# A change to a kernel

A Trainium2 kernel in raw Bass. Each change is traced through the code before it is run; then its result is given, and at the end why.

## The inputs

From the reference program:

~~~python
kernel_name = 'mk_conv_preact_d2_conv_nhwc128_r4_1607e8'
~~~

The reference program's inputs, by name, type and shape:

~~~text
x: float32 [1, 96, 96, 32]
L0_conv_mask: float32 [1, 96, 96]
L0_conv_ln_gamma: float32 [32]
L0_conv_ln_beta: float32 [32]
L0_conv_w_bias: float32 [4, 32]
L0_conv_wq: float32 [4, 32, 32]
L0_conv_wk: float32 [4, 32, 32]
L0_conv_wv: float32 [4, 32, 32]
L0_conv_wg: float32 [4, 32, 32]
L0_conv_bg: float32 [4, 32]
L0_conv_wo: float32 [32, 128]
L0_conv_bo: float32 [32]
L1_conv_mask: float32 [1, 96, 96]
L1_conv_ln_in_w: float32 [32]
L1_conv_ln_in_b: float32 [32]
L1_conv_a_g_w: float32 [32, 32]
L1_conv_a_g_b: float32 [32]
L1_conv_a_p_w: float32 [32, 32]
L1_conv_a_p_b: float32 [32]
L1_conv_b_g_w: float32 [32, 32]
L1_conv_b_g_b: float32 [32]
L1_conv_b_p_w: float32 [32, 32]
L1_conv_b_p_b: float32 [32]
L1_conv_g_w: float32 [32, 32]
L1_conv_g_b: float32 [32]
L1_conv_ln_out_w: float32 [32]
L1_conv_ln_out_b: float32 [32]
L1_conv_z_w: float32 [32, 32]
L1_conv_z_b: float32 [32]
~~~

## The kernel

This version passes the check below. Parts that the changes do not touch are left out, as marked.

~~~python
from contextlib import ExitStack
import concourse.bass as bass
from concourse import mybir
N = 96
C = 32
H = 4
HD = H * C
COPIES = 4
P = 128
TOKENS = N * N
GROUP = 4
BLOCKS = N // GROUP
GN = GROUP * N
CHUNKS = 4
CB = BLOCKS // CHUNKS
BODY = 8
SLOTS = 4
GATES = 3
VALUES = 2
# ... lines 20 to 25 stand in the diff
EPS = 1e-5
INF = 1e9
def triangle_kernel(nc, x, mask0, gamma0, beta0, w_bias, wq, wk, wv, wg, bg, wo, bo,
                    mask1, ln_in_w, ln_in_b, a_g_w, a_g_b, a_p_w, a_p_b, b_g_w, b_g_b, b_p_w, b_p_b,
                    g_w, g_b, ln_out_w, ln_out_b, z_w, z_b, out):
# ... lines 31 to 36 left out
    with ctx:
        def sb(name, shape, dt=f32):
            return ctx.enter_context(nc.sbuf_tensor(name, shape, dt))
        def sem(name):
            return ctx.enter_context(nc.semaphore(name))
        maps = sb("maps", [N, 3, BLOCKS, GROUP, C])
        xt = maps[:, 0]
        res = sb("res", [N, BLOCKS, GROUP, C])
        work = maps[:, 1]
        square = maps[:, 2]
        gate_sb = sb("gate_sb", [N, BLOCKS, GROUP, C])
        x_stack = sb("x_stack", [P, GROUP, BLOCKS, N], f32r)
# ... lines 49 to 63 left out
        tri_in2 = sb("tri_in2", [C, C])
        wz_in = sb("wz_in", [C, C])
        bg_col = sb("bg_col", [HD, 1])
        bg_half = sb("bg_half", [HD, 1])
        bo_row = sb("bo_row", [N, C])
# ... lines 69 to 75 stand in the diff
        mask_parts = sb("mask_parts", [N, 2, H, N])
        mask1_t = sb("mask1_t", [N, N])
        w_all = sb("w_all", [P, 3 * HD + H + 6 + C])
        w_hi = sb("w_hi", [P, 3 * HD], f32r)
        wa_st = sb("wa_st", [P, HD], f32r)
# ... lines 81 to 101 stand in the diff
        bias_lo = sb("bias_lo", [P, 2, GROUP, H, N], f32r)
        neg_max = sb("neg_max", [N, BODY, H])
        den = sb("den", [N, BODY, H])
        rden = sb("rden", [N, BODY, H])
        probs = sb("probs", [N, SLOTS, H, N])
# ... lines 107 to 111 left out
        SHARED = max(3 * BLOCKS * N, 2 * C * N + BLOCKS * N)
        shared = sb("shared", [P, SHARED])
        x_t = shared[:, 0:BLOCKS * N].rearrange("p (b j) -> p b j", j=N)
        raw_t = x_t
        centered_t = shared[:, BLOCKS * N:2 * BLOCKS * N].rearrange("p (b j) -> p b j", j=N)
        squares_t = shared[:, 2 * BLOCKS * N:3 * BLOCKS * N].rearrange("p (b j) -> p b j", j=N)
        x_parts = shared[:, BLOCKS * N:3 * BLOCKS * N].rearrange("p (t b j) -> p t b j", t=2, j=N)
        ab = shared[0:N, 0:2 * C * N].rearrange("k (t h i) -> k t h i", t=2, h=C)
        zn_t = shared[:, 2 * C * N:2 * C * N + BLOCKS * N].rearrange("p (b j) -> p b j", j=N)
        tn_t = zn_t
# ... lines 122 to 129 left out
        z_const = free[0:N, 0:HD]
        z_centering = free[:, HD:2 * HD]
        z_scaled = free[:, 2 * HD:3 * HD]
        z_centered = free[:, 3 * HD:4 * HD]
        beta_wide = free[:, 4 * HD:4 * HD + N]
# ... lines 135 to 142 stand in the diff
        banks = [psum[:, n * BANK:(n + 1) * BANK] for n in range(8)]
        bank_ug = banks[0]
        bank_v = banks[1]
        bank_w = banks[7]
        bank_stat = banks[6]
        bank_t = banks[2]
        bank_o = banks[3]
        bank_s = banks[4:8]
        x_loaded = [sem(f"x_loaded{f}") for f in range(GROUP)]
        weights_loaded = sem("weights_loaded")
        weights2_loaded = sem("weights2_loaded")
# ... lines 154 to 156 left out
        consts_made = sem("consts_made")
# ... lines 158 to 164 left out
        prep2_copied = sem("prep2_copied")
# ... lines 166 to 179 left out
        centering_ready = sem("centering_ready")
        d_done = sem("d_done")
        d_squared = sem("d_squared")
        normed = sem("normed")
        centered = sem("centered")
# ... lines 185 to 191 stand in the diff
        z_prep_mm = sem("z_prep_mm")
        z_prep_copied = sem("z_prep_copied")
        gate_scaled = sem("gate_scaled")
        const_gated = sem("const_gated")
        root_inverted = sem("root_inverted")
# ... lines 197 to 208 left out
        u_lo = sem("u_lo")
        staged = [sem(f"staged{n}") for n in range(2)]
# ... lines 211 to 213 left out
        g_ready = sem("g_ready")
# ... lines 215 to 227 left out
        proj_done = sem("proj_done")
        gates_ready = sem("gates_ready")
        ab_ready = sem("ab_ready")
        tri_done = sem("tri_done")
        tri_copied = sem("tri_copied")
        tn_ready = sem("tn_ready")
        z_done = sem("z_done")
        out_ready = sem("out_ready")
        stored = sem("stored")
# ... lines 237 to 266 stand in the diff
        def raw_bank(q, layer):
# ... lines 268 to 285 stand in the diff
            at = slice(n * CB, (n + 1) * CB)
            return eng.tensor_tensor(tri_centered[:, at], tri_t[:, at],
                                     tok[:, 1, at].unsqueeze(2).to_broadcast([N, CB, C, GROUP]), ALU.subtract)
        def scale_gates(eng, q):
            at = slice(4 * q, 4 * q + 4)
            return eng.tensor_tensor(gate_sb[:, at], gate_sb[:, at],
                                     tok[:, 3, at].unsqueeze(3).to_broadcast([N, 4, GROUP, C]), ALU.mult)
        block = ctx.enter_context(nc.Block())
        @block.sync
        def _(sp):
            for f in range(GROUP):
                sp.dma_start(xt[:, :, f, :],
                             x[0, f * BLOCKS:(f + 1) * BLOCKS].rearrange("b j c -> j b c")).then_inc(x_loaded[f], 16)
            for n, v in enumerate(norm_rows):
                sp.dma_start(norm_in[n:n + 1, :], row(v)).then_inc(weights_loaded, 16)
            sp.dma_start(mask1_in[:, :], mask1[0]).then_inc(weights2_loaded, 16)
            sp.dma_start(tri_in2[:, :], b_p_w).then_inc(weights2_loaded, 16)
            sp.dma_start(wz_in[:, :], z_w).then_inc(weights2_loaded, 16)
# ... lines 304 to 315 stand in the diff
            sp.wait_ge(transposed, QUADS)
            sp.wait_ge(biased, CHUNKS)
            for t in range(2):
                sp.dma_start(mask_flat[t * GROUP:(t + 1) * GROUP],
                             mask_parts[:, t].rearrange("i h k -> i (h k)")).then_inc(mask_spread, 16)
            sp.wait_ge(bias_copied, QUADS)
            for h in range(H):
# ... lines 323 to 333 stand in the diff
                        sp.dma_start(
                            u_st[k * C:(k + 1) * C, p].bitcast(f32).rearrange("c h f k -> c h (f k)"),
                            u_split[:, p, t].bitcast(f32)).then_inc(staged[p], 16)
            def step_sp(r, m):
                if m % GROUP or not live(r, m + GROUP):
                    return
                g = group(r, m) + 1
                need(sp, scores_done, GROUP * (g - 1))
                stage(g, par(m + GROUP))
                if m == 0 and live(r, BODY + GROUP * (FIRST_STACK - 2)):
                    need(sp, stacked_more, 16 * COPIES * r)
                    stack(2 * r + FIRST_STACK, 2, stacked_more)
            sp.wait_ge(stacked, 16 * COPIES)
# ... lines 347 to 353 stand in the diff
                for f in range(GROUP):
                    sp.dma_start(out[0, f * BLOCKS:(f + 1) * BLOCKS][at].rearrange("b j c -> j b c"),
                                 square[:, at, f, :]).then_inc(stored, 16)
            sp.wait_ge(stored, 16 * STORES * GROUP)
        @block.gpsimd
        def _(pool):
# ... lines 360 to 366 left out
            for n, at in enumerate(zeros):
                pool.memset(at, 0.0).then_inc(zeroed, 1)
                pool.wait_ge(zeroed, n + 1)
            pool.wait_ge(weights_loaded, WEIGHT_DMAS)
            over_heads = mask_v[:, None, :].to_broadcast([N, H, N])
            pool.tensor_scalar(mask_v[:, :], mask_in[:, :], -1.0, INF, ALU.add, ALU.mult).then_inc(mask_split, 1)
# ... lines 373 to 379 left out
            for n in range(CHUNKS):
                rows = slice(n * CB, (n + 1) * CB)
                pool.tensor_tensor(res[:, rows], xt[:, rows], bo_row[:, None, None, :].to_broadcast([N, CB, GROUP, C]),
                                   ALU.add).then_inc(biased, 1)
            def normalise(r, m):
                if not live(r, m):
                    return
                pool.wait_ge(rden_ready, BODY * r + m + 1)
# ... lines 388 to 417 stand in the diff
        @block.scalar
        def _(act):
            act.dma_start(mask_in[:, :], mask0[0]).then_inc(weights_loaded, 16)
            act.dma_start(wq_in[:, :, :], wq.rearrange("h d c -> d h c")).then_inc(weights_loaded, 16)
            act.dma_start(wk_in[:, :, :], wk.rearrange("h d c -> d h c")).then_inc(weights_loaded, 16)
# ... lines 423 to 427 left out
            act.dma_start(bo_row[:, :], row(bo).to_broadcast([N, C])).then_inc(weights_loaded, 16)
            def raw_copy(q, layer):
                act.wait_ge(raw_transposed, QUADS * layer + q + 1)
                act.activation(raw_t[:, 4 * q:4 * q + 4].rearrange("p b j -> p (b j)"),
                               banks[raw_bank(q, layer)][:, 0:GN], ACT.Copy,
# ... lines 433 to 435 left out
            def norm_front(layer):
                for q in range(layer and RAW_EARLY, QUADS):
# ... lines 438 to 441 left out
                act.activation(squares_t, raw_t, ACT.Square, bias=stat[:, QUADS + 1:QUADS + 2],
                               accum_out=stat[:, QUADS + 2:QUADS + 3]).then_inc(chan_squared, 1)
# ... lines 444 to 446 left out
                act.activation(stat[:, QUADS + 4:QUADS + 5], stat[:, QUADS + 3:QUADS + 4],
                               ACT.Sqrt).then_inc(root_ready, 1)
                for q in range(QUADS):
                    act.wait_ge(d_done, QUADS * layer + q + 1)
                    act.activation(work[:, 4 * q:4 * q + 4].rearrange("j b f c -> j (b f c)"),
                                   banks[q][0:N, :], ACT.Square).then_inc(d_squared, 1)
# ... lines 453 to 460 left out
            def first_weights():
                act.wait_ge(weights_loaded, WEIGHT_DMAS)
                act.activation(wq_in[:, :, :], wq_in[:, :, :], ACT.Copy, scale=float(C) ** -0.5).then_inc(wq_scaled, 1)
                act.activation(w_wide[0:H], wb_in[:, :].unsqueeze(2).to_broadcast([H, C, GROUP]), ACT.Copy)
                act.activation(norm_wide[:, :, :], norm_in[:, :].unsqueeze(2).to_broadcast([6, C, GROUP]),
                               ACT.Copy).then_inc(widened, 1)
            def first_copies():
                act.wait_ge(prep_mm, 1)
                act.activation(w_all[:, :], bank_w[:, 0:W_ALL], ACT.Copy).then_inc(prep_copied, 1)
                act.wait_ge(weights2_loaded, WEIGHT2_DMAS)
                act.activation(w_wide2, wz_in[:, :].unsqueeze(2).to_broadcast([C, C, GROUP]),
                               ACT.Copy).then_inc(widened, 1)
            def second_diagonals(f):
# ... lines 474 to 476 left out
                if f == GROUP - 1:
                    act.activation(mask1_t[:, :], bank_w[0:N, C:C + N], ACT.Copy).then_inc(prep2_copied, 1)
# ... lines 479 to 484 left out
            act.activation(w_all[:, 0:PW + 2], bank_w[:, 0:PW + 2], ACT.Copy).then_inc(tri_stack_copied, 1)
            act.wait_ge(consts_made, CONSTS)
            act.wait_ge(prep_copied, 1)
            for f in range(GROUP):
                act.activation(wb_diag[:, :, f], w_all[:, 3 * HD:3 * HD + H], ACT.Copy, scale=members[:, f:f + 1])
            act.activation(gb[:, :], w_all[:, 3 * HD + H:3 * HD + H + 6], ACT.Copy).then_inc(scales_ready, 1)
            act.wait_ge(scales_ready, 1)
            for b in range(QUADS + BIAS_AFTER):
                if b < QUADS:
                    act.wait_ge(transposed, b + 1)
                    act.activation(x_t[:, 4 * b:4 * b + 4, :].rearrange("p b j -> p (b j)"), banks[6 + b % 2][:, 0:GN],
                                   ACT.Identity, scale=gb[:, 0:1], bias=gb[:, 1:2]).then_inc(x_t_ready, 1)
                if b >= BIAS_AFTER:
                    q = b - BIAS_AFTER
                    act.wait_ge(bias_mm, q + 1)
                    act.activation(bias_t[:, 4 * q:4 * q + 4, :].rearrange("p b j -> p (b j)"),
                                   banks[q][0:GROUP * H, 0:GN], ACT.Copy).then_inc(bias_copied, 1)
# ... lines 502 to 504 left out
            def step_act(r, m):
                if not live(r, m):
                    if BODY * r + m - N < RAW_EARLY:
                        raw_copy(BODY * r + m - N, 1)
                    return
                s = BODY * r + m
                act.wait_ge(max_ready, s + 1)
                need(act, t_done, s + 1 - SLOTS)
                for h in range(H):
                    e = act.activation(probs[:, m % SLOTS, h], bank_s[m % 4][0:N, h * N:(h + 1) * N],
                                       ACT.Exp, bias=neg_max[:, m, h:h + 1], accum_out=den[:, m, h:h + 1])
                e.then_inc(exp_done, 1)
                if m % GROUP == 3 and live(r, m + U_AHEAD * GROUP):
                    act.wait_ge(staged[par(m + GROUP)], 16 * STAGED * uses(r, m + GROUP))
# ... lines 519 to 521 left out
            def gate_of(g, p):
                act.wait_ge(g_done, g + 1)
                act.activation(g_sb[:, p].rearrange("p i q -> p (i q)"), bank_ug[:, 0:GN], ACT.Tanh,
                               scale=0.5, bias=bg_half[:, 0:1]).then_inc(g_ready, 1)
            high_part(0, 0)
            act.activation(bg_half[:, :], bg_col[:, :], ACT.Copy, scale=0.5)
            act.activation(wo_t[:, :], w_all[:, 3 * HD + H + 6:W_ALL], ACT.Copy, scale=0.5)
            high_part(1, 1)
            act.wait_ge(bias_ready, 1)
            act.activation(bias_lo[0:N, 1], bias_lo[0:N, 0, 0:1].bitcast(f32).to_broadcast([N, GROUP, H, N]),
# ... lines 532 to 538 stand in the diff
            def zn_copy(q):
                act.wait_ge(transposed, QUADS + q + 1)
                act.activation(zn_t[:, 4 * q:4 * q + 4, :].rearrange("p b j -> p (b j)"), banks[6 + q % 2][:, 0:GN],
# ... lines 542 to 557 stand in the diff
                               banks[4 + b % 4][0:N, 0:GN].rearrange("p (h f b) -> p h f b", h=GROUP, f=GROUP),
                               ACT.Copy).then_inc(tri_copied, 1)
            for q in range(QUADS):
                act.wait_ge(block_t, q + 1)
                act.activation(tn_t[:, 4 * q:4 * q + 4, :].rearrange("p b j -> p (b j)"), banks[q % 4][:, 0:GN],
# ... lines 563 to 574 left out
        def _(dve):
# ... lines 576 to 580 left out
            def split(dst, hi, src, lows):
                return dve.scalar_tensor_tensor(dst, hi.bitcast(f32), lows, src, ALU.mult, ALU.add)
            for k in range(COPIES):
                dve.memset(lo_w[k * C:(k + 1) * C, :], -1.0 if k >= COPIES // 2 else 0.0)
            link(dve.memset(ones_r[:, :].bitcast(f32), 0.0))
            link(dve.memset(tri_b[:, :].bitcast(f32), 0.0))
            link(dve.memset(ones_r[0:2, :].bitcast(f32), 1.0))
            dve.wait_ge(ident_made, 1)
            link(dve.tensor_copy(ident_r[:, :], ident[:, 0:N]))
            dve.tensor_reduce(members[:, :], ident[:, :].rearrange("p (c f) -> p f c", f=GROUP), AX.X,
                              ALU.add).then_inc(consts_made, 1)
            dve.tensor_reduce(per_member[:, :], ident[:, :].rearrange("p (f c) -> p f c", f=GROUP), AX.X, ALU.add)
            link(dve.tensor_reduce(per_channel[:, :], ident[:, :].rearrange("p (f c) -> p c f", f=GROUP), AX.X, ALU.add))
            link(dve.tensor_scalar(per_member[:, :], per_member[:, :], 1.0 / C, None, ALU.mult))
            dve.tensor_scalar(averaging[:, :, :], per_channel[:, None, :].to_broadcast([P, GROUP, C]), 1.0 / TOKENS,
# ... lines 596 to 602 stand in the diff
            def norm_front(src, layer):
                def by_channel(n):
                    return stat[:, QUADS + n:QUADS + n + 1]
                dve.wait_ge(raw_copied, QUADS * (layer + 1))
                dve.tensor_reduce(by_channel(0), stat[:, 0:QUADS], AX.X, ALU.add).then_inc(chan_total, 1)
                dve.wait_ge(chan_mm, 2 * layer + 1)
                dve.tensor_scalar(by_channel(1), bank_stat[:, 0:1], -1.0, None, ALU.mult).then_inc(mean_ready, 1)
# ... lines 610 to 615 left out
                dve.tensor_scalar(centering_r[:, :, :], centering[:, :, :], by_channel(5), None,
                                  ALU.mult).then_inc(centering_ready, 1)
# ... lines 618 to 621 left out
                for q in range(QUADS):
                    at = slice(4 * q, 4 * q + 4)
                    dve.wait_ge(d_squared, QUADS * layer + q + 1)
                    ins = dve.tensor_reduce(tok[:, 0, at], by_layer(work, layer)[:, at].rearrange("j b c f -> j b f c"),
# ... lines 626 to 628 left out
                for q in range(QUADS):
                    at = slice(4 * q, 4 * q + 4)
                    if layer:
                        dve.tensor_tensor(square[:, at],
                                          banks[q][0:N, :].rearrange("j (b f c) -> j b f c", c=C, f=GROUP),
                                          tok[:, 3, at].unsqueeze(3).to_broadcast([N, 4, GROUP, C]),
                                          ALU.mult).then_inc(normed, 1)
                    else:
                        dve.tensor_tensor(by_blocks(square)[:, at],
                                          banks[q][0:N, :].rearrange("j (b c f) -> j b c f", c=C, f=GROUP),
                                          tok[:, 3, at].unsqueeze(2).to_broadcast([N, 4, C, GROUP]),
                                          ALU.mult).then_inc(normed, 1)
            def inverse_root(before):
                dve.tensor_scalar(tok[:, 1], tok[:, 0], 1.0 / C, EPS, ALU.mult, ALU.add).then_inc(var_ready, 1)
                dve.wait_ge(root_ready, before + 1)
                link(dve.reciprocal(tok[:, 3], tok[:, 2]))
            def z_preparation():
                dve.scalar_tensor_tensor(z_centering.rearrange("p (c f) -> p c f", f=GROUP),
                                         members[:, None, :].to_broadcast([P, C, GROUP]), -1.0 / C,
                                         ident[:, :].rearrange("p (c f) -> p c f", f=GROUP), ALU.mult, ALU.add)
                dve.tensor_scalar(z_scaled, tri_z[:, :, :].rearrange("p f c -> p (f c)"), gb[:, 4:5], None, ALU.mult)
                dve.tensor_copy(beta_wide, gb[:, 5:6].to_broadcast([P, N])).then_inc(z_prepared, 1)
            def weight_stacks():
                dve.wait_ge(prep_copied, 1)
                link(dve.tensor_copy(w_hi[:, :], w_all[:, 0:3 * HD]))
                for n, dst in enumerate((wa_st, wv_st, wg_st)):
                    to = dst[:, :] if n else dst[:, :].rearrange("p (c h) -> p h c", h=H)
                    hi, w = (t[:, n * HD:(n + 1) * HD] for t in (w_hi, w_all))
# ... lines 657 to 659 left out
            def chunk(n):
                return slice(n * CB, (n + 1) * CB)
            def tri_deviations():
# ... lines 663 to 670 left out
                dve.tensor_scalar(tok[:, 1], tok[:, 3], 1.0 / C, None, ALU.mult).then_inc(tri_mean_ready, 1)
# ... lines 672 to 679 left out
                dve.tensor_scalar(tok[:, 1], tok[:, 0], 1.0 / C, EPS, ALU.mult, ALU.add).then_inc(var_ready, 1)
# ... lines 681 to 684 left out
            for b in range(QUADS):
                at = slice(4 * b, 4 * b + 4)
                dve.wait_ge(x_t_ready, b + 1)
                link(dve.tensor_copy(x_parts[:, 0, at, :].bitcast(f32r), x_t[:, at, :]))
                dve.tensor_tensor(x_parts[:, 1, at, :].bitcast(f32r), x_t[:, at, :], x_parts[:, 0, at, :],
                                  ALU.subtract).then_inc(parts_ready, 1)
            dve.wait_ge(weights2_loaded, WEIGHT2_DMAS)
            link(dve.tensor_copy(rows_hi[:, :], rows_in[:, :]))
            split(tri_b[0:2, :], rows_hi[:, :], rows_in[:, :], lo_row[:, 0:1]).then_inc(rows_split, 1)
            def low_part(g, p):
                dve.wait_ge(u_hi, g + 1)
                dve.tensor_tensor(u_split[:, p, 1], bank_ug[:, 0:GN], u_split[:, p, 0].bitcast(f32),
                                  ALU.subtract).then_inc(u_lo, 1)
# ... lines 698 to 705 left out
            dve.tensor_copy(bias_lo[0:N, 0, 1:GROUP],
                            bias_lo[0:N, 0, 0:1].bitcast(f32).to_broadcast([N, GROUP - 1, H, N])).then_inc(bias_ready, 1)
            def minus_max(r, m):
                dve.wait_ge(scores_done, BODY * r + m + 1)
                dve.tensor_reduce(neg_max[:, m % BODY, :],
                                  bank_s[m % 4][0:N, 0:H * N].rearrange("p (h k) -> p h k", h=H),
                                  AX.X, ALU.max, negate=True).then_inc(max_ready, 1)
            def step_dve(r, m):
                s = BODY * r + m
# ... lines 715 to 719 left out
                if n == 1 and live(r, m):
                    g = group(r, m)
                    dve.wait_ge(v_done, g + 1)
                    need(dve, pv_done, GROUP * g - GROUP)
                    dve.tensor_copy(v_sb[0:N, par(m)].rearrange("p i c -> p (i c)"),
                                    bank_v[0:N, :]).then_inc(v_ready, 1)
# ... lines 726 to 734 stand in the diff
                    need(dve, pv_done, s - T_BEHIND - 1)
                    dve.tensor_copy(probs_t[0:N, (m - T_BEHIND) % 2].rearrange("p h q -> p (h q)"),
                                    bank_t[0:N, 0:H * N]).then_inc(t_ready, 1)
                if live(r, m - 1):
                    dve.wait_ge(exp_done, s)
                    at = (m - 1) % BODY
                    dve.reciprocal(rden[:, at, :], den[:, at, :]).then_inc(rden_ready, 1)
                if n == 3 and live(r, m - GROUP):
                    g, p = group(r, m - GROUP), par(m - GROUP)
                    dve.wait_ge(pv_done, GROUP * g + GROUP)
                    dve.wait_ge(g_ready, g + 1)
                    dve.scalar_tensor_tensor(o_sb[:, p].rearrange("p i q -> p (i q)"),
# ... lines 747 to 761 stand in the diff
            for q in range(QUADS):
                at = slice(4 * q, 4 * q + 4)
                dve.wait_ge(z_done, q + 1)
                need(dve, gate_scaled, q)
                link(dve.tensor_tensor(square[:, at],
                                       z_bank(q)[0:N, :].rearrange("p (b f c) -> p b f c", f=GROUP, c=C),
                                       gate_sb[:, at], ALU.mult))
                dve.tensor_tensor(square[:, at], square[:, at], res[:, at], ALU.add).then_inc(out_ready, 1)
        @block.tensor
        def _(pe):
            pe.wait_ge(ident_made, 1)
            def fourfold(bank, at, w, moving):
                for k in range(COPIES):
                    mm = pe.matmul(bank[k * C:(k + 1) * C, at], w, moving, start=True, stop=True)
                return mm
            def wide(w):
                return w.rearrange("p c f -> p (c f)")
            def raw_transposes(src, q, layer):
                for n in range(4):
                    mm = pe.transpose(banks[raw_bank(q, layer)][:, n * N:(n + 1) * N],
                                      src[:, 4 * q + n].rearrange("j f c -> j (f c)"), ident[0:N, 0:N])
                mm.then_inc(raw_transposed, 1)
            def norm_front(src, layer):
                for q in range(layer and RAW_EARLY, QUADS):
# ... lines 786 to 788 left out
                pe.matmul(bank_stat[:, 0:1], mean, stat[:, QUADS:QUADS + 1], start=True, stop=True).then_inc(chan_mm, 1)
# ... lines 790 to 792 left out
                pe.matmul(bank_stat[:, 1:2], mean, stat[:, QUADS + 2:QUADS + 3],
# ... lines 794 to 797 left out
                for q in range(QUADS):
                    for n in range(4):
                        to = banks[q][0:N, n * HD:(n + 1) * HD]
                        if layer:
                            mm = pe.matmul(to.rearrange("j (f c) -> j f c", f=GROUP), centered_t[:, 4 * q + n, :],
                                           centering_r[:, :, :].rearrange("p c f -> p f c"), start=True, stop=True)
                        else:
                            mm = pe.matmul(to, centered_t[:, 4 * q + n, :],
                                           centering_r[:, :, :].rearrange("p c f -> p (c f)"), start=True, stop=True)
                    mm.then_inc(d_done, 1)
                if layer:
                    pe.wait_ge(z_prepared, 1)
# ... lines 810 to 816 stand in the diff
                need(pe, read, q - 1)
                if layer and q == 1:
                    pe.wait_ge(z_prep_copied, 1)
                for n in range(4):
                    src = (square[:, 4 * q + n].rearrange("p f c -> p (f c)") if layer else
                           by_blocks(square)[:, 4 * q + n].rearrange("p c f -> p (c f)"))
                    mm = pe.transpose(banks[6 + q % 2][:, n * N:(n + 1) * N], src, ident[0:N, 0:N])
                mm.then_inc(transposed, 1)
            def first_weights():
                pe.wait_ge(weights_loaded, WEIGHT_DMAS)
                pe.wait_ge(wq_scaled, 1)
                for h in range(H):
                    fourfold(bank_w, slice(h * C, (h + 1) * C), wk_in[:, h, :], wq_in[:, h, :])
                fourfold(bank_w, slice(HD, 2 * HD), wv_in[:, :], ident[:, :])
                fourfold(bank_w, slice(2 * HD, 3 * HD), wg_in[:, :], ident[:, :])
# ... lines 832 to 840 left out
            pe.wait_ge(consts_made, CONSTS)
# ... lines 842 to 844 left out
            pe.wait_ge(prep2_copied, 1)
            fourfold(bank_w, slice(0, HD), tri_in[:, :], ident[:, :])
            fourfold(bank_w, slice(HD, PW), tri_in2[:, :], ident[0:C, 0:C])
            fourfold(bank_w, slice(PW, PW + 2), norm_in[:, :], ident[0:6, 2:4]).then_inc(tri_stack_mm, 1)
            pe.wait_ge(tri_stack_copied, 1)
            for b in range(QUADS + BIAS_AFTER - 1):
                if b < QUADS:
                    block_transposes(b, 0, x_t_ready)
                q = b - BIAS_AFTER + 1
                if q >= 0:
                    pe.wait_ge(x_t_ready, q + 1)
                    if not q:
                        pe.wait_ge(scales_ready, 1)
                    pe.matmul(banks[q][0:GROUP * H, 0:GN], wb_diag[:, :, :].rearrange("p h f -> p (h f)"),
# ... lines 859 to 865 stand in the diff
                pe.matmul(bank_ug[:, 0:GN], wa_st[:, :], x_block(g), start=True, stop=True).then_inc(u_done, 1)
            def scores_of(r, m):
                g, p, i = group(r, m), par(m), m % GROUP
                if i == 0:
# ... lines 870 to 876 stand in the diff
                          start=False, stop=True).then_inc(scores_done, 1)
            def step_pe(r, m):
                s = BODY * r + m
# ... lines 880 to 886 stand in the diff
                if n == 0 and live(r, m):
# ... lines 888 to 901 stand in the diff
                                       start=True, stop=True)
# ... lines 903 to 909 stand in the diff
                    if m > GROUP:
                        pe.wait_ge(stacked_more, 16 * COPIES * (r + 1))
                    if live(r, m - 2 - Y_AFTER):
                        pe.wait_ge(y_added, group(r, m - 2 - Y_AFTER) + 1)
                    u_projection(group(r, m) + U_AHEAD)
                if live(r, m - T_BEHIND):
                    pe.wait_ge(probs_ready, s - T_BEHIND + 1)
                    need(pe, t_ready, s - T_BEHIND)
                    for h in range(H):
                        mm = pe.transpose(bank_t[0:N, h * N:(h + 1) * N], probs[:, (m - T_BEHIND) % SLOTS, h, :],
                                          ident[0:N, 0:N])
                    mm.then_inc(t_done, 1)
                if live(r, m - PV_BEHIND):
# ... lines 923 to 925 left out
                    if i == 0:
                        pe.wait_ge(v_ready, g + 1)
                        need(pe, o_ready, g)
                    for h in range(H):
                        mm = pe.matmul(bank_o[h * C:(h + 1) * C, i * N:(i + 1) * N],
                                       v_sb[:, p, i, h * C:(h + 1) * C], probs_t[:, j % 2, h, :],
                                       start=True, stop=True)
                    mm.then_inc(pv_done, 1)
# ... lines 934 to 936 left out
            u_projection(1)
            pe.wait_ge(zeroed, ZEROED)
            pe.wait_ge(bias_ready, 1)
            scores_of(0, 0)
            pe.wait_ge(bias_ready, 2)
# ... lines 942 to 971 stand in the diff
                    h = b * GROUP + n
                    mm = pe.matmul(banks[4 + b % 4][0:N, n * N:(n + 1) * N], ab[:, 1, h, :], ab[:, 0, h, :],
                                   start=True, stop=True)
                mm.then_inc(tri_done, 1)
            pe.wait_ge(tri_copied, TRI_BANKS)
            for q in range(QUADS + Z_AFTER):
                if q < QUADS:
                    need(pe, tn_ready, q - 3)
                    for n in range(4):
                        mm = pe.transpose(banks[q % 4][:, n * N:(n + 1) * N],
                                          tri_t[:, 4 * q + n].rearrange("p c f -> p (c f)"), ident[0:N, 0:N])
                    mm.then_inc(block_t, 1)
                z = q - Z_AFTER
                if z >= 0:
                    pe.wait_ge(tn_ready, z + 1)
                    for n in range(4):
                        mm = pe.matmul(z_bank(z)[0:N, n * HD:(n + 1) * HD], tn_t[:, 4 * z + n, :], z_centered,
                                       start=True, stop=True)
                    mm.then_inc(z_done, 1)
# ... lines 991 to 1010 left out
~~~

## The check

Each version is built for the chip and then run in the instruction-level simulator with its race detector on. The run must end, and the outputs must be finite and agree with the reference within bounds. A version can fail by a data race, a semaphore race, a deadlock, NaN or inf, wrong values, a read of memory that it has not written, or a refusal by the build. The simulator fills memory that was never written with NaN and refuses most reads of bytes that still belong to an earlier tile.

## Change 1, to the kernel above

~~~diff
--- before.py
+++ after.py
@@ -20,6 +20,8 @@
 PW = (GATES + VALUES) * C
 BANK = 512
 QUADS = BLOCKS // 4
+TRIO = 3
+SETS = BLOCKS // TRIO
 TRI_BANKS = C // GROUP
 FIRST_STACK = 4
 STORES = 3
@@ -69,7 +71,7 @@
         norm_in = sb("norm_in", [6, C])
         norm_wide = sb("norm_wide", [6, C, GROUP])
         gb = sb("gb", [P, 6])
-        rows_in = sb("rows_in", [2, C])
+        rows_in = sb("rows_in", [2, PW + C])
         mask_in = sb("mask_in", [N, N])
         mask1_in = sb("mask1_in", [N, N])
         mask_v = sb("mask_v", [N, N])
@@ -81,21 +83,19 @@
         wv_st = sb("wv_st", [P, HD], f32r)
         wg_st = sb("wg_st", [P, HD], f32r)
         table = sb("table", [1, 4])
-        bias_rows = sb("bias_rows", [P, PW])
-        ones = sb("ones", [P, N])
         members = sb("members", [P, GROUP])
         wb_diag = sb("wb_diag", [P, H, GROUP])
         w_wide = sb("w_wide", [H, C, GROUP])
         wo_t = sb("wo_t", [HD, C])
         tri_z = sb("tri_z", [P, GROUP, C])
-        tri_b = sb("tri_b", [P, C], f32r)
-        rows_hi = sb("rows_hi", [2, C], f32r)
+        tri_b = sb("tri_b", [P, PW + C], f32r)
+        rows_hi = sb("rows_hi", [2, PW + C], f32r)
         lo_row = sb("lo_row", [2, 1])
         ones_r = sb("ones_r", [P, N], f32r)
         stat = sb("stat", [P, QUADS + 6])
         tok = sb("tok", [N, 4, BLOCKS, GROUP])
+        masked = sb("masked", [N, 2, GROUP, TRIO, VALUES * C])
         u_split = sb("u_split", [P, 2, 2, GN], f32r)
-        xs = sb("xs", [P, 2, GROUP, N], f32r)
         u_st = sb("u_st", [P, 2, H, GROUP, N], f32r)
         pair_bias = sb("pair_bias", [N, H, N])
         bias_hi = sb("bias_hi", [P, H, N], f32r)
@@ -135,8 +135,7 @@
         gate_const = v_sb[0:N].rearrange("j s i c -> j s (i c)").rearrange("j s (b f c) -> j s b f c", f=GROUP, c=C)
         mask_flat = maps[0:2 * GROUP].rearrange("p t b f c -> p (t b f c)").rearrange(
             "p (b n) -> p b n", b=BLOCKS)
-        gates_ab, masked = (probs.rearrange("j s h k -> j (s h k)")[:, t * 3 * HD * VALUES:(t + 1) * 3 * HD * VALUES]
-                            .rearrange("j (s f c) -> j s f c", s=3, f=GROUP) for t in range(2))
+        gates_ab = probs.rearrange("j s h k -> j (s h k)").rearrange("j (s f b c) -> j s f b c", s=2, f=GROUP, b=TRIO)
         bias_t = gate_sb[0:GROUP * H].rearrange("p b f c -> p (b f c)")[:, 0:BLOCKS * N].rearrange(
             "p (b j) -> p b j", j=N)
         psum = ctx.enter_context(nc.psum_tensor("psum", [P, 8 * BANK], f32))
@@ -185,7 +184,7 @@
         squared = sem("squared")
         tri_stack_mm = sem("tri_stack_mm")
         tri_stack_copied = sem("tri_stack_copied")
-        gates_masked = sem("gates_masked")
+        values_masked = sem("values_masked")
         tri_mean_ready = sem("tri_mean_ready")
         last_centered = sem("last_centered")
         z_prepared = sem("z_prepared")
@@ -237,30 +236,25 @@
         def row(v):
             return v.rearrange("(o c) -> o c", o=1)
         def need(eng, s, value):
-            if not isinstance(value, int) or value > 0:
+            if value > 0:
                 eng.wait_ge(s, value)
         tri_weights = [a_g_w, b_g_w, g_w, a_p_w]
-        tri_biases = [a_g_b, b_g_b, g_b, a_p_b, b_p_b]
+        tri_biases = [a_g_b, b_g_b, g_b, a_p_b, b_p_b, z_b]
         norm_rows = [gamma0, beta0, ln_in_w, ln_in_b, ln_out_w, ln_out_b]
         S_AHEAD, T_BEHIND, PV_BEHIND = 2, 3, 4
         U_AHEAD = 3
         Y_AFTER = 2 * GROUP + 1
         STEPS = N - GROUP + Y_AFTER + 2
         def live(r, m):
-            return 0 <= BODY * r + m < N if isinstance(r, int) else True
+            return 0 <= BODY * r + m < N
         def group(r, m):
             return r * (BODY // GROUP) + m // GROUP
         def par(m):
             return (m // GROUP) % 2
         def uses(r, m):
             return r + m // BODY + 1
-        def run_steps(eng, step):
-            for m in range(BODY):
-                step(0, m)
-            with eng.Fori(1, N // BODY - 2) as r:
-                for m in range(BODY):
-                    step(r, m)
-            for s in range(N - 2 * BODY, STEPS):
+        def run_steps(step):
+            for s in range(STEPS):
                 step(s // BODY, s % BODY)
         BIAS_AFTER = 3
         RAW_EARLY = 4
@@ -268,18 +262,20 @@
             return (q + 4 * layer) % 8
         ZN_AHEAD = 4
         Z_AFTER = 2
-        CONST_EARLY = 3
         W_ALL = 3 * HD + H + 6 + C
-        CONSTS = 5
-        STAGED = 6
+        CONSTS = 4
+        STAGED = 5
         ZEROED = 4
         WEIGHT_DMAS = 16 * (9 + len(norm_rows))
-        WEIGHT2_DMAS = 16 * (4 + len(tri_weights) + len(tri_biases))
-        def projection_bank(b, f):
-            return GROUP * (b % 2) + f
-        def projections(b, at):
-            n = projection_bank(b, 0)
-            return psum[0:N, n * BANK:(n + GROUP) * BANK].rearrange("p (f x) -> p f x", f=GROUP)[:, :, at]
+        WEIGHT2_DMAS = 16 * (3 + len(tri_weights) + len(tri_biases))
+        def projection_bank(n, f):
+            return banks[GROUP * (n % 2) + f]
+        def projections(n, at):
+            first = GROUP * (n % 2)
+            outs = psum[0:N, first * BANK:(first + GROUP) * BANK].rearrange("p (f x) -> p f x", f=GROUP)[:, :, 0:TRIO * PW]
+            return outs.rearrange("p f (b c) -> p f b c", b=TRIO)[:, :, :, at]
+        def trio(n):
+            return slice(TRIO * n, TRIO * n + TRIO)
         def z_bank(q):
             return banks[4 + q] if q < 4 else banks[q - 2]
         def center_chunk(eng, n):
@@ -304,12 +300,11 @@
             for n, w in enumerate(tri_weights):
                 sp.dma_start(tri_in[n * C:(n + 1) * C, :], w).then_inc(weights2_loaded, 16)
             for n, v in enumerate(tri_biases):
-                sp.dma_start(bias_rows[0:P:C, n * C:(n + 1) * C], row(v).to_broadcast([GROUP, C])).then_inc(weights2_loaded, 16)
-            sp.dma_start(rows_in[:, :], row(z_b).to_broadcast([2, C])).then_inc(weights2_loaded, 16)
+                sp.dma_start(rows_in[:, n * C:(n + 1) * C], row(v).to_broadcast([2, C])).then_inc(weights2_loaded, 16)
             def stack(at, blocks, done):
                 for k in range(COPIES):
-                    sp.dma_start(x_stack[k * C:(k + 1) * C, :, bass.ds(at, blocks), :].bitcast(f32).rearrange("c f b j -> c f (b j)"),
-                                 x_parts[:, k % 2, bass.ds(at, blocks), :].rearrange("p b j -> p (b j)")).then_inc(done, 16)
+                    sp.dma_start(x_stack[k * C:(k + 1) * C, :, at:at + blocks, :].bitcast(f32).rearrange("c f b j -> c f (b j)"),
+                                 x_parts[:, k % 2, at:at + blocks, :].rearrange("p b j -> p (b j)")).then_inc(done, 16)
             sp.wait_ge(parts_ready, FIRST_STACK // 4)
             stack(0, FIRST_STACK, stacked)
             sp.wait_ge(mask_split, 3)
@@ -323,11 +318,8 @@
                 sp.dma_start(pair_bias[:, h, :], bias_t[h * GROUP:(h + 1) * GROUP]).then_inc(bias_spread, 16)
             sp.wait_ge(zeroed, ZEROED)
             def stage(g, p):
-                sp.dma_start(xs[:, p].bitcast(f32),
-                             x_stack[:, :, bass.ds(g, 1), :].rearrange("p f b j -> p f (b j)").bitcast(f32)
-                             ).then_inc(staged[p], 16)
                 sp.dma_start(bias_lo[N:N + 2, p].bitcast(f32).rearrange("t f h k -> t f (h k)"),
-                             mask_flat[:, bass.ds(g, 1), :]).then_inc(staged[p], 16)
+                             mask_flat[:, g:g + 1, :]).then_inc(staged[p], 16)
                 for t, split_done in enumerate((u_hi, u_lo)):
                     sp.wait_ge(split_done, g + 1)
                     for k in (2 * t, 2 * t + 1):
@@ -347,7 +339,7 @@
             sp.wait_ge(mask_spread, 32)
             stage(0, 0)
             sp.wait_ge(parts_ready, QUADS)
-            run_steps(sp, step_sp)
+            run_steps(step_sp)
             for n in range(STORES):
                 at = slice(n * BLOCKS // STORES, (n + 1) * BLOCKS // STORES)
                 sp.wait_ge(out_ready, (n + 1) * QUADS // STORES)
@@ -388,30 +380,19 @@
                 pool.tensor_tensor(probs[:, m % SLOTS], probs[:, m % SLOTS],
                                    rden[:, m, :].unsqueeze(2).to_broadcast([N, H, N]),
                                    ALU.mult).then_inc(probs_ready, 1)
-            run_steps(pool, normalise)
-            pool.wait_ge(prep2_copied, 1)
-            for b in range(BLOCKS):
-                pool.wait_ge(gates_ready, 2 * b + 1)
-                need(pool, ab_ready, b - 2)
-                pool.tensor_tensor(masked[:, b % 3], gates_ab[:, b % 3],
-                                   mask1_t[:, :].rearrange("p (f b) -> p f b", f=GROUP)[:, :, b:b + 1]
-                                   .to_broadcast([N, GROUP, VALUES * C]), ALU.mult).then_inc(gates_masked, 1)
+            run_steps(normalise)
             pool.wait_ge(z_prep_copied, 1)
-            pool.wait_ge(gates_ready, 2 * BLOCKS)
-            def gate_constant(q):
+            for q in range(QUADS):
                 at = slice(4 * q, 4 * q + 4)
+                pool.wait_ge(gates_ready, 2 * -(-(4 * q + 4) // TRIO))
                 constant = z_const.rearrange("j (f c) -> j f c", f=GROUP)[:, None, :, :].to_broadcast([N, 4, GROUP, C])
                 pool.tensor_tensor(gate_const[:, q % 2], gate_sb[:, at], constant, ALU.mult).then_inc(const_gated, 1)
                 pool.wait_ge(const_gated, 2 * q + 1)
                 pool.tensor_tensor(res[:, at], res[:, at], gate_const[:, q % 2], ALU.add).then_inc(const_gated, 1)
                 pool.wait_ge(const_gated, 2 * q + 2)
-            for q in range(CONST_EARLY):
-                gate_constant(q)
             pool.wait_ge(tri_mean_ready, 1)
             for n in range(CHUNKS // 2, CHUNKS):
                 center_chunk(pool, n).then_inc(last_centered, 1)
-            for q in range(CONST_EARLY, QUADS):
-                gate_constant(q)
             pool.wait_ge(root_inverted, 1)
             for q in range(1, QUADS):
                 scale_gates(pool, q).then_inc(gate_scaled, 1)
@@ -532,7 +513,7 @@
                            ACT.Copy).then_inc(bias_copy, 1)
             act.wait_ge(staged[0], 16 * STAGED)
             high_part(2, 0)
-            run_steps(act, step_act)
+            run_steps(step_act)
             load_table(2, ACT.Sqrt)
             norm_front(1)
             load_table(3, ACT.Sigmoid)
@@ -542,16 +523,15 @@
                                ACT.Identity, scale=w_all[:, PW:PW + 1], bias=w_all[:, PW + 1:PW + 2]).then_inc(zn_ready, 1)
             for q in range(ZN_AHEAD):
                 zn_copy(q)
-            for b in range(BLOCKS):
-                if b == 1:
+            for n in range(SETS):
+                if n == 1:
                     for q in range(ZN_AHEAD, QUADS):
                         zn_copy(q)
-                act.wait_ge(proj_done, b + 1)
-                need(act, gates_masked, b - 2)
-                act.activation(gates_ab[:, b % 3],
-                               projections(b, slice(0, VALUES * C)), ACT.Sigmoid).then_inc(gates_ready, 1)
-                act.activation(gate_sb[:, b],
-                               projections(b, slice(VALUES * C, GATES * C)), ACT.Sigmoid).then_inc(gates_ready, 1)
+                act.wait_ge(values_masked, n + 1)
+                need(act, ab_ready, n - 1)
+                act.activation(gates_ab[:, n % 2], projections(n, slice(0, VALUES * C)), ACT.Sigmoid).then_inc(gates_ready, 1)
+                act.activation(gate_sb[:, trio(n)].rearrange("j b f c -> j f b c"),
+                               projections(n, slice(VALUES * C, GATES * C)), ACT.Sigmoid).then_inc(gates_ready, 1)
             for b in range(TRI_BANKS):
                 act.wait_ge(tri_done, b + 1)
                 act.activation(tri_t[:, :, b * GROUP:(b + 1) * GROUP, :].rearrange("p b h f -> p h f b"),
@@ -596,7 +576,6 @@
                               None, ALU.mult).then_inc(consts_made, 1)
             dve.tensor_tensor(centering[:, :, :], ident[:, :].rearrange("p (f c) -> p c f", f=GROUP),
                               per_member[:, None, :].to_broadcast([P, C, GROUP]), ALU.subtract).then_inc(consts_made, 1)
-            dve.memset(ones[:, :], 1.0).then_inc(consts_made, 1)
             dve.tensor_scalar(lo_row[:, :], ident[0:2, 1:2], -1.0, None, ALU.mult)
             link(dve.memset(ident_r[N:P, :].bitcast(f32), 0.0))
             dve.memset(ident_r[N:N + 2, :].bitcast(f32), 1.0).then_inc(consts_made, 1)
@@ -726,9 +705,9 @@
                 if n == 2 and live(r, m - 1 - Y_AFTER):
                     g = group(r, m - 1 - Y_AFTER)
                     dve.wait_ge(y_done, g + 1)
-                    dve.wait_ge(g_ready, min(g + 3, BLOCKS) if isinstance(r, int) else g + 3)
+                    dve.wait_ge(g_ready, min(g + 3, BLOCKS))
                     dve.wait_ge(biased, CHUNKS)
-                    rows = res[:, bass.ds(g, 1)].rearrange("p b f c -> p (b f c)")
+                    rows = res[:, g:g + 1].rearrange("p b f c -> p (b f c)")
                     dve.tensor_tensor(rows, bank_ug[0:N, GN:BANK], rows, ALU.add).then_inc(y_added, 1)
                 if live(r, m - T_BEHIND):
                     dve.wait_ge(t_done, s - T_BEHIND + 1)
@@ -747,15 +726,21 @@
                                              g_sb[:, p].rearrange("p i q -> p (i q)"), 1.0, bank_o[:, 0:GN],
                                              ALU.add, ALU.mult).then_inc(o_ready, 1)
             minus_max(0, 0)
-            run_steps(dve, step_dve)
+            run_steps(step_dve)
             dve.wait_ge(y_added, BLOCKS)
             norm_front(res, 1)
-            for b in range(BLOCKS):
-                dve.wait_ge(gates_ready, 2 * b + 2)
-                dve.wait_ge(gates_masked, b + 1)
-                dve.tensor_tensor(ab.rearrange("k t h (f b) -> k f (t h) b", f=GROUP)[:, :, :, b],
-                                  projections(b, slice(GATES * C, PW)), masked[:, b % 3],
-                                  ALU.mult).then_inc(ab_ready, 1)
+            dve.wait_ge(prep2_copied, 1)
+            mask_rows = mask1_t[:, :].rearrange("p (f b) -> p f b", f=GROUP)
+            for n in range(SETS):
+                dve.wait_ge(proj_done, n + 1)
+                need(dve, ab_ready, n - 1)
+                dve.tensor_tensor(masked[:, n % 2], projections(n, slice(GATES * C, PW)),
+                                  mask_rows[:, :, trio(n)].unsqueeze(3).to_broadcast([N, GROUP, TRIO, VALUES * C]),
+                                  ALU.mult).then_inc(values_masked, 1)
+                dve.wait_ge(values_masked, n + 1)
+                dve.wait_ge(gates_ready, 2 * n + 1)
+                dve.tensor_tensor(ab.rearrange("k t h (f b) -> k f b (t h)", f=GROUP)[:, :, trio(n)],
+                                  masked[:, n % 2], gates_ab[:, n % 2], ALU.mult).then_inc(ab_ready, 1)
             tri_deviations()
             dve.wait_ge(const_gated, 2 * QUADS)
             link(scale_gates(dve, 0))
@@ -810,7 +795,7 @@
                     z_weights = tri_z[:, :, :].rearrange("p f c -> p (f c)")
                     pe.matmul(bank_w[:, 0:HD], z_centering, z_scaled, start=True, stop=True)
                     pe.matmul(bank_w[0:N, HD:2 * HD], ones_r[:, :],
-                              tri_b[:, None, :].to_broadcast([P, GROUP, C]), start=True, stop=False)
+                              tri_b[:, None, PW:PW + C].to_broadcast([P, GROUP, C]), start=True, stop=False)
                     pe.matmul(bank_w[0:N, HD:2 * HD], beta_wide, z_weights, start=False, stop=True).then_inc(z_prep_mm, 1)
             def block_transposes(q, layer, read):
                 pe.wait_ge(normed, QUADS * layer + q + 1)
@@ -859,7 +844,7 @@
                               x_t[:, 4 * q:4 * q + 4, :].rearrange("p b j -> p (b j)"),
                               start=True, stop=True).then_inc(bias_mm, 1)
             def x_block(g):
-                return x_stack[:, :, bass.ds(g, 1), :].rearrange("p f b j -> p f (b j)")
+                return x_stack[:, :, g:g + 1, :].rearrange("p f b j -> p f (b j)")
             def u_projection(g):
                 need(pe, u_lo, g)
                 need(pe, g_ready, g - 2)
@@ -870,7 +855,7 @@
                     pe.wait_ge(staged[p], 16 * STAGED * uses(r, m))
                 need(pe, exp_done, BODY * r + m - 3)
                 scores = bank_s[m % 4][0:N, 0:H * N]
-                pe.matmul(scores, xs[:, p, i, :], u_st[:, p, :, i, :], start=True, stop=False)
+                pe.matmul(scores, x_stack[:, i, g, :], u_st[:, p, :, i, :], start=True, stop=False)
                 pe.matmul(scores, ident_r[:, :], bias_hi[:, :, :].rearrange("p h k -> p (h k)"),
                           start=False, stop=False)
                 pe.matmul(scores, ident_r[:, :], bias_lo[:, p, i].rearrange("p h k -> p (h k)"),
@@ -880,7 +865,7 @@
                 n = m % GROUP
                 if live(r, m + S_AHEAD):
                     scores_of(r, m + S_AHEAD)
-                if isinstance(r, int) and N <= s < N + RAW_EARLY:
+                if N <= s < N + RAW_EARLY:
                     pe.wait_ge(exp_done, s - 3)
                     pe.wait_ge(y_added, 4 * (s - N) + 4)
                     raw_transposes(res, s - N, 1)
@@ -888,14 +873,14 @@
                     g, p = group(r, m), par(m)
                     need(pe, v_ready, g)
                     for i in range(GROUP):
-                        mm = pe.matmul(bank_v[0:N, i * HD:(i + 1) * HD], xs[:, p, i, :], wv_st[:, :],
+                        mm = pe.matmul(bank_v[0:N, i * HD:(i + 1) * HD], x_stack[:, i, g, :], wv_st[:, :],
                                        start=True, stop=True)
                     mm.then_inc(v_done, 1)
                 if n == 1 and live(r, m - Y_AFTER):
                     g, p = group(r, m - Y_AFTER), par(m - Y_AFTER)
                     pe.wait_ge(o_ready, g + 1)
-                    pe.wait_ge(u_lo, min(g + 5, BLOCKS) if isinstance(r, int) else g + 5)
-                    pe.wait_ge(g_ready, min(g + 2, BLOCKS) if isinstance(r, int) else g + 2)
+                    pe.wait_ge(u_lo, min(g + 5, BLOCKS))
+                    pe.wait_ge(g_ready, min(g + 2, BLOCKS))
                     need(pe, y_added, g)
                     for i in range(GROUP):
                         mm = pe.matmul(bank_ug[0:N, GN + i * C:GN + (i + 1) * C], o_sb[:, p, i, :], wo_t[:, :],
@@ -903,7 +888,7 @@
                     mm.then_inc(y_done, 1)
                 if n == 1 and live(r, m):
                     g = group(r, m)
-                    pe.wait_ge(u_lo, min(g + 3, BLOCKS) if isinstance(r, int) else g + 3)
+                    pe.wait_ge(u_lo, min(g + 3, BLOCKS))
                     need(pe, g_ready, g)
                     pe.matmul(bank_ug[:, 0:GN], wg_st[:, :], x_block(g), start=True, stop=True).then_inc(g_done, 1)
                 if n == 3 and live(r, m + U_AHEAD * GROUP):
@@ -942,30 +927,32 @@
             scores_of(0, 1)
             u_projection(2)
             pe.wait_ge(bias_copy, 1)
-            run_steps(pe, step_pe)
+            run_steps(step_pe)
             pe.wait_ge(y_added, BLOCKS)
             norm_front(res, 1)
-            def project(b):
-                need(pe, ab_ready, b - 1)
+            def project(n):
+                need(pe, gates_ready, 2 * (n - 1))
                 for f in range(GROUP):
-                    pe.matmul(banks[projection_bank(b, f)][0:N, 0:PW], ones[f * C:f * C + 1, :],
-                              bias_rows[f * C:f * C + 1, :], start=True, stop=False)
-                for f in range(GROUP):
-                    at = slice(f * C, (f + 1) * C)
-                    mm = pe.matmul(banks[projection_bank(b, f)][0:N, 0:PW], zn_t[at, b, :], w_all[at, 0:PW],
-                                   start=False, stop=True)
+                    pe.matmul(projection_bank(n, f)[0:N, 0:TRIO * PW], ones_r[:, :],
+                              tri_b[:, None, 0:PW].to_broadcast([P, TRIO, PW]), start=True, stop=False)
+                for b in range(TRIO):
+                    for f in range(GROUP):
+                        at = slice(f * C, (f + 1) * C)
+                        mm = pe.matmul(projection_bank(n, f)[0:N, b * PW:(b + 1) * PW], zn_t[at, TRIO * n + b, :],
+                                       w_all[at, 0:PW], start=False, stop=b == TRIO - 1)
                 mm.then_inc(proj_done, 1)
             for q in range(ZN_AHEAD):
                 block_transposes(q, 1, zn_ready)
-            for b in range(BLOCKS):
-                if b == 0:
+            for n in range(SETS):
+                if n == 0:
                     pe.wait_ge(zn_ready, 1)
-                if b == 1:
+                if n == 1:
                     for q in range(ZN_AHEAD, QUADS):
                         block_transposes(q, 1, zn_ready)
                     pe.wait_ge(zn_ready, QUADS)
-                project(b)
-            pe.wait_ge(ab_ready, BLOCKS)
+                project(n)
+            pe.wait_ge(gates_ready, 2 * SETS)
+            pe.wait_ge(ab_ready, SETS)
             for b in range(TRI_BANKS):
                 need(pe, tri_copied, b - 3)
                 for n in range(GROUP):
~~~

### Trace

1. The hunks, in order:
 - TRIO=3 and SETS=8 are added.
 - `rows_in`, `tri_b` and `rows_hi` widen to 192 columns.
 - `bias_rows`, `ones` and `xs` go. `masked` becomes its own tensor.
 - `gates_ab` takes all of `probs`.
 - `gates_masked` becomes `values_masked`.
 - `tri_biases` gains `z_b`.
 - `live` and `run_steps` lose the Fori loop.
 - CONSTS becomes 4, STAGED becomes 5, and the WEIGHT2 count is rewritten.
 - Projection banks hold three blocks.
 - SP drops the `xs` DMA.
 - Pool drops masking and merges its gate loop.
 - ACT and DVE loop over sets.
 - PE reads `x_stack` directly, and `project` is rewritten.

2. Constants. `weights2_loaded` gets mask1, tri_in2 and wz_in (3), four weights and six biases: 13 DMAs, and the constant is 3+4+6=13. `consts_made` keeps members, averaging, centering and `ident_r`, which is 4. A stage issues one `bias_lo` DMA and two copies for each of two splits, which is 5. All three agree.

3. Bias rows. Six rows of 32 fill 192 = PW+C, with z_b at 160:192, and the z matmul now reads `tri_b[:, None, PW:PW + C]`. `lo_row` is 0 and -1, so `split` gives row 0 the rounded value and row 1 the remainder. `ones_r` is 1 in rows 0 and 1 and 0 elsewhere, and `tri_b` is zeroed over its full width. The product is therefore hi+lo of each bias. The z matmul already read `tri_b` earlier on PE, so `project` follows that read on the same queue. The values are right.

4. Is Fori unrolling equivalent? STEPS = 96-4+9+2 = 103, so s runs 0..102, with the old tail from 80 included. The old `live` was always true for r=1..9. At r=1 the new `live(1, m-9)` is tested only for n==1, and m=1 gives 0, which is live. `live(1, m-10)` at m=2 gives 0, and `m-11` at m=3 gives 0. At r=9, `m+12` reaches 91, still below 96. No step changes its contents.

5. Can scores read `x_stack[:, i, g, :]` before its stack DMA lands, now that the copy through `xs` is gone? Blocks 2r+4 and 2r+5 are issued in round r. At m=7 PE runs `pe.wait_ge(stacked_more, 16 * COPIES * (r + 1))` before `u_projection(2r+4)`. Scores for that block come later on PE, and those for 2r+5 later still. The last round is r=9, with blocks 22 and 23 and a wait for 640. Blocks 0..3 were read by `u_projection` through `x_block` already; that initial wait is in lines left out, but the same queue precedes the scores. No x block is ever rewritten by a stack. The waits on `u_st` and `bias_lo` still use `staged` at 80*uses. Closed.

6. Shapes. Three blocks of 160 are 480 fp32, inside a 512-column bank. `gates_ab` is 2*4*3*64 = 1536, which is 4*4*96 of `probs`. `ab` with (t h) merged has strides C*N=3072 and N=96, so h count 32 merges into one dimension of 64. The DVE operands have three free dimensions, as the layer-0 `normed` operation has. Only `projections` lies in PSUM for `masked`; the product reads SBUF only. The mask index f*24+b matches the output's (f b).

7. Accumulation. In each bank the `start=True` matmul covers 0:480, then three row-tile matmuls add to 160 columns each with `start=False`. The Trainium skill's PSUM page says the first matmul clears the bank's bits and sets those of the columns it writes, and later ones without the flag add where set; all 480 are set first. `stop` falls only on b=2, and the same page says that flag has no hardware effect. Each bank gets only the row tile of its own f, plus the full-height start.

8. Set hand-offs, by hand.
 - n=0: PE writes banks 0-3 after `zn_ready` 1, which covers zn blocks 0..3 while 0..2 are needed. DVE waits `proj_done` 1 and writes masked[0], `values_masked` 1. ACT waits for that, then reads the same banks, so DVE and ACT do not meet in a bank. `gates_ready` becomes 1, then 2. DVE waits `values_masked` 1 and `gates_ready` 1, and `ab_ready` becomes 1.
 - n=1: PE first runs transposes 4 and 5 and waits `zn_ready` 6, so banks 6 and 7 are emptied; banks 4 and 5 were read by `normed`, which those transposes wait for.
 - n=2: PE waits `gates_ready` 2, that is both ACT reads of set 0, each after DVE's read. DVE and ACT wait `ab_ready` 1 before reusing slot 0.
 - n=7: PE waits 12. The end waits are 16 and 8.

9. Does anything wait in a circle? ACT at n=1 copies zn quads 4 and 5 before waiting for `values_masked` 2. PE produces those transposes needing `zn_ready` 3 and 4, which precede set 0 on ACT. DVE at n=1 waits `proj_done` 2, which needs only those copies. No cycle appears.

10. Pool. The wait is `2 * -(-(4 * q + 4) // TRIO)`: q=0 gives 4 (blocks 0..5 ready, 0..3 read), q=2 gives 8 (0..11, 8..11 read), q=5 gives 16. `gate_sb` is read while ACT writes later sets, on disjoint blocks. `gate_const` overlays `v_sb`, whose PV reads ended before `y_added` 24 and so before any gate. Pool no longer reads `mask1_t`, and the `prep2_copied` wait moved to DVE, the new reader. `const_gated` still reaches 12.

11. Space. Growth is 6144 + 3*640 = 8064 bytes; removal is 640+384+3072 = 4096; net +3968 per partition. The printed tensors total 194524 bytes. Lines 49-63 and 107-111 are left out, holding ident, averaging, the weight inputs, `v_sb`, `g_sb`, `o_sb` and `probs_t`. Shapes inferred from their uses put these at roughly 17 KB, giving about 212000. The Trainium skill's SBUF page puts usable space near 208 KiB, 212992. The sum is close and cannot be completed from the printed lines, so a refusal stays possible and unproved.

12. Weighing. No ordering or value fault was found. The riskiest new access is the direct `x_stack` read in `scores_of`, closed by the `stacked_more` wait ahead of the earlier `u_projection`. The remaining doubt is the SBUF total. The forecast is a pass.

Verdict before the run: it passes the check (chance of passing: 77 in 100).

### Result

The version passed the check. It also gave the right result on a Trainium2 chip.

## Why change 1 passed

A near version failed with a data race:

~~~text
RaceCondition: Single-core race (core 0)
WRITE(masked) without proper synchronization with prior op READ(masked) which is DVE instruction #467, but this WRITE is only synchronized with DVE instructions through #466.
Prior Instruction I-2619 : DVE TensorTensor wait:S[gates_ready]>=1 out=[dt.float32@shared_set:[[8448, 96], [24, 4], [1, 3], [96, 64]]] in=[dt.float32@masked_set:[[768, 96], [1, 768]], dt.float32@probs_set:[[1536, 96], [1, 768]]] op=AluOpType.mult  update:S[ab_ready]++1
[cut]
~~~

From that version to this one:

~~~diff
--- before.py
+++ after.py
@@ -95,5 +95,5 @@
         stat = sb("stat", [P, QUADS + 6])
         tok = sb("tok", [N, 4, BLOCKS, GROUP])
-        masked = sb("masked", [N, GROUP, TRIO, VALUES * C])
+        masked = sb("masked", [N, 2, GROUP, TRIO, VALUES * C])
         u_split = sb("u_split", [P, 2, 2, GN], f32r)
         u_st = sb("u_st", [P, 2, H, GROUP, N], f32r)
@@ -734,5 +734,6 @@
             for n in range(SETS):
                 dve.wait_ge(proj_done, n + 1)
-                dve.tensor_tensor(masked[:, :, :, :], projections(n, slice(GATES * C, PW)),
+                need(dve, ab_ready, n - 1)
+                dve.tensor_tensor(masked[:, n % 2], projections(n, slice(GATES * C, PW)),
                                   mask_rows[:, :, trio(n)].unsqueeze(3).to_broadcast([N, GROUP, TRIO, VALUES * C]),
                                   ALU.mult).then_inc(values_masked, 1)
@@ -740,5 +741,5 @@
                 dve.wait_ge(gates_ready, 2 * n + 1)
                 dve.tensor_tensor(ab.rearrange("k t h (f b) -> k f b (t h)", f=GROUP)[:, :, trio(n)],
-                                  masked[:, :, :, :], gates_ab[:, n % 2], ALU.mult).then_inc(ab_ready, 1)
+                                  masked[:, n % 2], gates_ab[:, n % 2], ALU.mult).then_inc(ab_ready, 1)
             tri_deviations()
             dve.wait_ge(const_gated, 2 * QUADS)
@@ -951,4 +952,5 @@
                     pe.wait_ge(zn_ready, QUADS)
                 project(n)
+            pe.wait_ge(gates_ready, 2 * SETS)
             pe.wait_ge(ab_ready, SETS)
             for b in range(TRI_BANKS):
~~~

The easiest place to break is the reuse of `masked` on the Vector engine: the values of one set are written while the product of an earlier set may still be reading them.

In the passing version `masked[:, n % 2]` alternates two slots, and `need(dve, ab_ready, n - 1)` stands before the write. At n=1 the write goes to slot 1 and needs no wait. At n=2 it returns to slot 0 after `ab_ready` 1, the increment of set 0's product. At n=7 it takes slot 1 after `ab_ready` 6, the increment of set 5's product.

The near version had one buffer and no such wait. Its message names a DVE read of `masked` with `wait:S[gates_ready]>=1`, which is set 0's product (2*0+1). The later write is likely set 1's. It was ordered only through #466, likely set 0's own masking, which DVE awaits by `values_masked`.

The rule comes from the message: a later write on the same Vector queue still needs the earlier read's completion. The Trainium skill's Vector page gives the neighbouring case, a same-engine read after a write.

The diff also adds `pe.wait_ge(gates_ready, 2 * SETS)`. By the code, `ab_ready` 8 implies only `gates_ready` 15, while ACT's sixteenth activation still reads banks 4 to 7, which the triangle matmuls overwrite. No run shows that pair alone (not run).

The trace in hindsight. Step 8 decided it: "DVE and ACT wait `ab_ready` 1 before reusing slot 0", together with the end waits of 16 and 8. It did not say that a later write on the one DVE queue needs the earlier read's completion; the near version's message shows that it does.

Step 11's printed total of 194524 bytes and net growth of 3968 recount correctly. Its roughly 17 KB for unprinted tensors was a guess, and the result settles that doubt: the build found space. Step 5 rested on a left-out line for the first stack wait. The run on the chip supports the direct `x_stack` reads there too.

To carry over. When a loop on one Vector queue writes a scratch tile and a later instruction of that queue reads it, check that each rewrite of a slot stands behind a wait that covers that slot's last reader, or an explicit drain. When the last set's outputs share banks with the next phase, check that the closing wait counts every reader of those banks.
